# A change to a kernel

A Trainium2 kernel in Tile for eight cores. Each change is traced through the code before it is run; then its result is given, and at the end why.

## The inputs

From the reference program:

~~~python
kernel_name = 'mk_recurrent_d1_jaxref_r4_32292f'
~~~

The reference program's inputs, by name, type and shape, before any split over the cores:

~~~text
L0_attn_x: bfloat16 [1, 4096, 256]
L0_attn_ln_gamma: bfloat16 [256]
L0_attn_ln_beta: bfloat16 [256]
L0_attn_W_up: bfloat16 [256, 256]
L0_attn_b_up: bfloat16 [256]
L0_attn_conv_w: bfloat16 [128, 1, 3]
L0_attn_conv_b: bfloat16 [128]
L0_attn_W_delta: bfloat16 [128, 128]
L0_attn_b_delta: bfloat16 [128]
L0_attn_W_B: bfloat16 [128, 64]
L0_attn_W_C: bfloat16 [128, 64]
L0_attn_A_log: bfloat16 [128, 64]
L0_attn_D: bfloat16 [128]
L0_attn_W_down: bfloat16 [128, 256]
L0_attn_b_down: bfloat16 [256]
L0_ffn_gate: bfloat16 [256, 8]
L0_ffn_experts_w1: bfloat16 [8, 256, 1024]
L0_ffn_experts_w2: bfloat16 [8, 1024, 256]
L0_ffn_experts_w3: bfloat16 [8, 256, 1024]
~~~

## The kernel

This version passes the check below. Lines that stand in the diff are not repeated here, as marked.

~~~python
import numpy as np
import ml_dtypes
from contextlib import ExitStack
from concourse import mybir, bass
F = mybir.dt.float32
B = mybir.dt.bfloat16
U32 = mybir.dt.uint32
A = mybir.ActivationFunctionType
O = mybir.AluOpType
ET = mybir.EngineType
G = [list(range(8))]
CAP = 160
NE = 8
BF = ml_dtypes.bfloat16
EPS = 1e-5
def input_shard_spec():
    return {"L0_attn_A_log": (("core_a", "core_b", "hbm"), None)}
def _consts():
    ident = np.eye(128)
# ... lines 20 to 39 stand in the diff
    ).astype(np.float32)
    cf_d = nc.inline_tensor(fconst, name="cf32")
    mask_np = np.ones((8, 128), np.float32)
    mask_np[0] = 0
    mask_d = nc.inline_tensor(mask_np, name="hmask")
# ... lines 45 to 55 stand in the diff
        nc.vector.memset(xt[:, 1, :], 0.0)
        nc.vector.memset(xt[:, 5, :], 0.0)
        xr = x[0].rearrange("(p r q) h -> r q p h", p=4, r=8, q=128)
        xq = x[0].rearrange("(t q) h -> t q h", q=128)
        xh = x[0, 7 * 128:31 * 128].rearrange("(p r q) h -> r p q h", p=3, r=8, q=128)
        nc.sync.dma_start(out=xt[:, 0, :], in_=xr[bass.ds(pid, 1), :, 0, :].rearrange("o q h -> (o q) h"))
        nc.sync.dma_start(out=xt[0:2, 1, :], in_=xq[bass.ds((pid + 31) % 32, 1), 126:128, :].rearrange("o q h -> (o q) h"))
        nc.sync.dma_start(out=xt[:, 2:5, :], in_=xr[bass.ds(pid, 1), :, 1:4, :].rearrange("o q p h -> (o q) p h"))
        for p in range(3):
            nc.sync.dma_start(out=xt[2 * p:2 * p + 2, 5, :], in_=xh[bass.ds(pid, 1), p, 126:128, :].rearrange("o q h -> (o q) h"))
        hm = cp.tile([128, 1], F, name="hm")
        nc.sync.dma_start(out=hm[:], in_=mask_d[bass.ds(pid, 1), :].rearrange("o q -> q o"))
        wup = tp.tile([128, 2, 256], B, name="wup")
        nc.scalar.dma_start(out=wup[:], in_=ins["L0_attn_W_up"].rearrange("(k p) d -> p k d", p=128))
        gam = cp.tile([128, 2], B, name="gam")
        bet = cp.tile([128, 2], B, name="bet")
        bup = cp.tile([128, 2], B, name="bup")
        nc.scalar.dma_start(out=gam[:], in_=ins["L0_attn_ln_gamma"].rearrange("(k p) -> p k", p=128))
        nc.scalar.dma_start(out=bet[:], in_=ins["L0_attn_ln_beta"].rearrange("(k p) -> p k", p=128))
        nc.scalar.dma_start(out=bup[:], in_=ins["L0_attn_b_up"].rearrange("(k p) -> p k", p=128))
        cf = cp.tile([128, 138], F, name="cf")
        nc.gpsimd.dma_start(out=cf[:], in_=cf_d[:, :])
        identf = cf[:, 0:128]
        iota8 = cf[:, 128:136]
        slotid = cf[:, 136:138]
        vec = cp.tile([128, 6], B, name="vec")
        nc.scalar.dma_start(out=vec[:, 0:3], in_=ins["L0_attn_conv_w"].rearrange("d o k -> d (o k)"))
        for i, nm in enumerate(("L0_attn_conv_b", "L0_attn_b_delta", "L0_attn_D")):
            (nc.gpsimd if i else nc.scalar).dma_start(out=vec[:, 3 + i:4 + i], in_=ins[nm].rearrange("(p o) -> p o", o=1))
        wdl = cp.tile([128, 128], B, name="wdl")
        nc.gpsimd.dma_start(out=wdl[:], in_=ins["L0_attn_W_delta"][:, :])
        wb2 = cp.tile([128, 2, 64], B, name="wb2")
# ... lines 88 to 101 stand in the diff
        nc.sync.dma_start(out=alog[:], in_=ins["L0_attn_A_log"].rearrange("(j dd) n -> j (dd n)", dd=2))
        w1t, w3t, w2t = {}, {}, {}
        def load_w(e):
            w1t[e] = wp.tile([128, 2, 1024], B, name="w1", tag="w1")
            w3t[e] = wp.tile([128, 2, 1024], B, name="w3", tag="w3")
            w2t[e] = wp.tile([128, 8, 256], B, name="w2", tag="w2")
            nc.sync.dma_start(out=w1t[e][:], in_=ins["L0_ffn_experts_w1"][e].rearrange("(k p) i -> p k i", p=128))
            nc.sync.dma_start(out=w3t[e][:], in_=ins["L0_ffn_experts_w3"][e].rearrange("(k p) i -> p k i", p=128))
            nc.sync.dma_start(out=w2t[e][:], in_=ins["L0_ffn_experts_w2"][e].rearrange("(c p) h -> p c h", p=128))
        eps = cp.tile([128, 2], F, name="eps")
        nc.vector.memset(eps[:, 0:1], EPS)
        nc.vector.memset(eps[:, 1:2], EPS * EPS)
        for h in (wb2, wc2):
            nc.gpsimd.tensor_copy(out=h[:, 1, :], in_=h[:, 0, :])
        st6 = cp.tile([128, 6, 6], F, name="st6")
        mv = cp.tile([128, 6, 2], F, name="mv")
        lnw = cp.tile([128, 6], F, name="lnw")
        rs12 = cp.tile([128, 6], F, name="rs12")
        nb12 = cp.tile([128, 6], F, name="nb12")
        yn = tp.tile([128, 6, 256], F, name="yn")
        def ln(s0, s1):
            sl = slice(s0, s1)
# ... lines 124 to 135 stand in the diff
        wupg = cp.tile([128, 2, 256], B, name="wupg")
        for k in range(2):
            nc.vector.tensor_scalar(out=wupg[:, k, :], in0=wup[:, k, :], scalar1=gamf[:, k:k + 1], scalar2=None, op0=O.mult)
        pm = ps.tile([128, 2], F, name="pm", tag="M")
        for c in range(2):
            for k in range(2):
                nc.tensor.matmul(pm[:, c:c + 1], lhsT=wup[:, k, c * 128:(c + 1) * 128], rhs=bet[:, k:k + 1], start=k == 0, stop=k == 1)
        bias_up = cp.tile([128, 2], F, name="bias_up")
        nc.vector.tensor_tensor(out=bias_up[:], in0=pm[:], in1=bup[:], op=O.add)
        nc.vector.tensor_copy(out=vf[:], in_=vec[:])
        yn32 = tp.tile([128, 2, 4, 128], F, name="yn32")
        ub = cp.tile([128, 4, 128], B, name="ub")
# ... lines 148 to 154 stand in the diff
                for i, s in enumerate(slots):
                    nc.tensor.transpose(yT[k][:, i, 2:130], yn[:, s, k * 128:(k + 1) * 128], identf)
            ynb = cp.tile([128, 2, n, 130], B, name=f"ynb{g}")
# ... lines 158 to 163 stand in the diff
            lf = tp.tile([128, n, 130], F, name=f"lf{g}")
            nc.vector.tensor_scalar(out=lf[:], in0=lp[:], scalar1=bias_up[:, 0:1], scalar2=None, op0=O.add)
            if g == 0:
                nc.vector.tensor_scalar(out=lf[:, 0, 0:2], in0=lf[:, 0, 0:2], scalar1=hm[:], scalar2=None, op0=O.mult)
            c1 = tp.tile([128, n, 128], F, name=f"c1{g}")
            nc.vector.tensor_scalar(out=c1[:], in0=lf[:, :, 2:130], scalar1=vf[:, 2:3], scalar2=vf[:, 3:4], op0=O.mult, op1=O.add)
            nc.vector.scalar_tensor_tensor(out=c1[:], in0=lf[:, :, 1:129], scalar=vf[:, 1:2], in1=c1[:], op0=O.mult, op1=O.add)
            nc.vector.scalar_tensor_tensor(out=c1[:], in0=lf[:, :, 0:128], scalar=vf[:, 0:1], in1=c1[:], op0=O.mult, op1=O.add)
            eu = tp.tile([128, n, 128], F, name=f"eu{g}")
            nc.vector.tensor_scalar(out=eu[:], in0=c1[:], scalar1=-80.0, scalar2=None, op0=O.max)
            nc.scalar.activation(out=eu[:], in_=eu[:], func=A.Exp, scale=-1.0)
            nc.scalar.activation(out=eu[:], in_=eu[:], func=A.Ln, bias=1.0)
# ... lines 176 to 186 stand in the diff
            nc.scalar.activation(out=az[:], in_=az[:], func=A.Exp, scale=-1.0)
            nc.scalar.activation(out=az[:], in_=az[:], func=A.Ln, bias=1.0)
            dlf = tp.tile([128, n, 128], F, name=f"dlf{g}")
            nc.vector.tensor_scalar(out=dlf[:], in0=zd[:], scalar1=vf[:, 4:5], scalar2=0.0, op0=O.add, op1=O.max)
            b2l = tp.tile([128, n, 128], B, name=f"b2l{g}")
            nc.vector.tensor_copy(out=b2l[:], in_=bps[:])
            c2l = tp.tile([128, n, 128], B, name=f"c2l{g}")
            nc.scalar.activation(out=c2l[:], in_=cps[:], func=A.Copy)
            nc.vector.tensor_tensor(out=dlf[:], in0=dlf[:], in1=az[:], op=O.add)
            dul = tp.tile([128, n, 128], B, name=f"dul{g}")
            nc.vector.tensor_tensor(out=dul[:], in0=dlf[:], in1=u, op=O.mult)
# ... lines 198 to 236 stand in the diff
        rstd1 = cp.tile([128, 6], F, name="rstd1")
        std2 = cp.tile([128, 6], F, name="std2")
        nc.scalar.activation(out=lnv[:], in_=mv[:, :, 1], func=A.Ln, bias=eps[:, 0:1])
        nc.scalar.activation(out=rstd1[:], in_=lnv[:], func=A.Exp, scale=-0.5)
        nc.scalar.activation(out=std2[:], in_=lnw[:], func=A.Exp, scale=0.5)
        nc.vector.tensor_tensor(out=std2[:], in0=std2[:], in1=rstd1[:], op=O.mult)
        TS = [0, 2, 3, 4]
        lg = ps.tile([128, 4, 8], F, name="lg", tag="M")
        for p in range(4):
            for k in range(2):
                nc.tensor.matmul(lg[:, p, :], lhsT=yn32[:, k, p], rhs=gtf[:, k, :], start=k == 0, stop=k == 1)
        L = cp.tile([128, 4, 8], F, name="L")
        for p in range(4):
            nc.vector.tensor_scalar(out=L[:, p, :], in0=lg[:, p, :], scalar1=std2[:, TS[p]:TS[p] + 1], scalar2=None, op0=O.mult)
        m8 = cp.tile([128, 4, 8], F, name="m8")
        ix = cp.tile([128, 4, 8], U32, name="ix")
        for p in range(4):
            nc.vector.max(out=m8[:, p, :], in_=L[:, p, :])
            nc.vector.max_index(out=ix[:, p, :], in_max=m8[:, p, :], in_values=L[:, p, :])
        ixf = cp.tile([128, 4, 2], F, name="ixf")
        nc.vector.tensor_copy(out=ixf[:], in_=ix[:, :, 0:2])
        oh = [cp.tile([128, 4, 8], F, name=f"oh{i}") for i in range(2)]
        i8b = iota8.unsqueeze(1).broadcast_to((128, 4, 8))
        for i in range(2):
            nc.vector.tensor_tensor(out=oh[i][:], in0=i8b, in1=ixf[:, :, i:i + 1].broadcast_to((128, 4, 8)), op=O.is_equal)
        sel = cp.tile([128, 4, 8], B, name="sel")
        nc.vector.tensor_tensor(out=sel[:], in0=oh[0][:], in1=oh[1][:], op=O.add)
        dm = cp.tile([128, 4], F, name="dm")
        nc.vector.tensor_tensor(out=dm[:], in0=m8[:, :, 1], in1=m8[:, :, 0], op=O.subtract)
        w12 = cp.tile([128, 2, 4], F, name="w12")
        e2 = cp.tile([128, 4], F, name="e2")
        nc.scalar.activation(out=e2[:], in_=dm[:], func=A.Exp)
        nc.vector.tensor_scalar(out=w12[:, 0, :], in0=e2[:], scalar1=1.0, scalar2=None, op0=O.add)
        nc.vector.reciprocal(out=w12[:, 0, :], in_=w12[:, 0, :])
        nc.vector.tensor_tensor(out=w12[:, 1, :], in0=e2[:], in1=w12[:, 0, :], op=O.mult)
        for i in range(2):
            nc.vector.tensor_tensor(out=oh[i][:], in0=oh[i][:], in1=w12[:, i, :].unsqueeze(2).broadcast_to((128, 4, 8)), op=O.mult)
        tokw = cp.tile([128, 4, 8], F, name="tokw")
        nc.vector.tensor_tensor(out=tokw[:], in0=oh[0][:], in1=oh[1][:], op=O.add)
        pp = ps.tile([128, 4, 8], F, name="pp", tag="M")
        for p in range(4):
            for p2 in range(p + 1):
                nc.tensor.matmul(pp[:, p, :], lhsT=tri if p2 == p else ones, rhs=sel[:, p2, :], start=p2 == 0, stop=p2 == p)
        pos = cp.tile([128, 4, 8], F, name="pos")
        nc.vector.scalar_tensor_tensor(out=pos[:], in0=pp[:], scalar=1.0, in1=sel[:], op0=O.add, op1=O.mult)
        nc.vector.tensor_scalar(out=pos[:], in0=pos[:], scalar1=-1.0, scalar2=None, op0=O.add)
        posd = dp.tile([32, 128], B, name="posd")
        ptp = ps.tile([32, 128], F, name="ptp", tag="M")
# ... lines 285 to 293 stand in the diff
        for p in range(4):
            s = TS[p]
            nc.vector.tensor_scalar(out=xnb[:, p, :], in0=xt[:, s, :], scalar1=rstd1[:, s:s + 1], scalar2=nb1[:, s:s + 1], op0=O.mult, op1=O.add)
        tokwb = cp.tile([128, 4, 8], B, name="tokwb")
        nc.vector.tensor_copy(out=tokwb[:], in_=tokw[:])
        sr = cp.tile([128, 4, 128], B, name="sr")
        us = cp.tile([128, 4, 128], B, name="us")
        def right():
            rp = ps.tile([128, 4, 128], F, name="rp", tag="Gp", bufs=4)
            for g, (a, b) in enumerate(((0, 1), (1, 4))):
                for k in range(2):
                    nc.tensor.matmul(rp[:, a:b, :], lhsT=wupg[:, k, 128:256], rhs=yb[g][:, k, :, 2:130], start=k == 0, stop=k == 1)
            nc.scalar.activation(out=sr[:], in_=rp[:], func=A.Silu, bias=bias_up[:, 1:2])
# ... lines 307 to 314 stand in the diff
        def gather(e):
            P = sp.tile([128, 4, CAP], B, name="P", tag="P", bufs=2)
            for p in range(4):
                nc.vector.tensor_scalar(out=P[:, p, :], in0=iota, scalar1=pos[:, p, e:e + 1], scalar2=None, op0=O.is_equal)
            xgp = ps.tile([128, 2, CAP], F, name="xgp", tag="Gp", bufs=4)
            for hk in range(2):
                for p in range(4):
# ... lines 322 to 328 stand in the diff
                nc.tensor.matmul(wsp[:, 0:1], lhsT=P[:, p, 0:128], rhs=tokwb[:, p, e:e + 1], start=p == 0, stop=p == 3)
            for p in range(4):
                nc.tensor.matmul(wsp[:, 1:2], lhsT=P4[:, p].rearrange("p a b -> p (a b)"), rhs=tokwb[:, p, e:e + 1], start=p == 0, stop=p == 3)
            nc.vector.tensor_copy(out=wsf[:, e, :], in_=wsp[:])
            hid[e] = sp.tile([128, 8, CAP], B, name="hid", tag="hid", bufs=2)
        def unit(e, i):
            ics = UN[i]
            n = len(ics)
            gp = ps.tile([128, 3, CAP], F, name="gp", tag="Gp", bufs=4)
            up = ps.tile([128, 3, CAP], F, name="up", tag="Gp", bufs=4)
            for dst, w in ((gp, w1t[e]), (up, w3t[e])):
                for a, ic in enumerate(ics):
                    for k in range(2):
                        nc.tensor.matmul(dst[:, a, :], lhsT=w[:, k, ic * 128:(ic + 1) * 128], rhs=xg[e][:, k, :], start=k == 0, stop=k == 1)
            sg = sp.tile([128, 3, CAP], B, name="sg", tag="sg", bufs=2)
            nc.scalar.activation(out=sg[:, 0:n], in_=gp[:, 0:n], func=A.Silu)
            nc.vector.tensor_tensor(out=hid[e][:, ics[0]:ics[0] + n, :], in0=sg[:, 0:n], in1=up[:, 0:n], op=O.mult)
        def down(e):
            ep = ps.tile([128, 256], F, name="ep", tag="M")
            for ic in range(8):
                nc.tensor.matmul(ep[:], lhsT=hid[e][:, ic, 0:128], rhs=w2t[e][:, ic, :], start=ic == 0, stop=ic == 7)
            nc.scalar.activation(out=eo[:, e, 0, :], in_=ep[:], func=A.Copy, scale=wsf[:, e, 0:1])
            ep2 = ps.tile([128, 256], F, name="ep2", tag="M")
            for h in range(2):
                for c in range(4):
                    nc.tensor.matmul(ep2[32 * c:32 * c + 32, :], lhsT=hid[e][:, 4 * h + c, 128:160], rhs=w2t[e][:, 4 * h + c, :], start=h == 0, stop=h == 1, tile_position=(0, 32 * c))
# ... lines 355 to 362 stand in the diff
                for i in range(2):
                    p = 2 * p2 + i
                    for e in range(NE):
                        for b in range(2):
                            nc.tensor.matmul(fp[:, i, :], lhsT=PT[:, e, b, p, :], rhs=eo[:, e, b, :],
                                             start=(e == 0 and b == 0), stop=(e == NE - 1 and b == 1))
                nc.scalar.activation(out=gb[:, 2 * p2:2 * p2 + 2, :], in_=fp[:], func=A.Silu)
            bb = bdn[:].unsqueeze(1).broadcast_to((128, 4, 256))
            nc.gpsimd.tensor_tensor(out=base[:], in0=xnb[:], in1=bb, op=O.add)
# ... lines 372 to 424 stand in the diff
            nc.vector.tensor_tensor(out=gt[:], in0=gt[:], in1=us[:, p], op=O.add)
            op = ps.tile([128, 256], F, name="op", tag="M")
            nc.tensor.matmul(op[:], lhsT=gt[:], rhs=wdn[:], start=True, stop=True)
            of = sp.tile([128, 256], F, name="of", tag="of", bufs=2)
            nc.vector.tensor_tensor(out=of[:], in0=op[:], in1=gb[:, p, :], op=O.mult)
            ob = sp.tile([128, 256], B, name="ob", tag="ob", bufs=2)
            nc.vector.tensor_tensor(out=ob[:], in0=of[:], in1=base[:, p, :], op=O.add)
            ev = sp.tile([128, 8, 256], B, name="ev", tag="ev", bufs=2)
            with tc.collective(replica_groups=G, shared_outs=[ev[:]], sems=1) as cc:
# ... lines 434 to 470 stand in the diff
        for w in range(3):
            E(2)
            down(2 * w)
            load_w(2 * w + 3)
            E(1)
            R()
            down(2 * w + 1)
            if 2 * w + 4 < 8:
                load_w(2 * w + 4)
            E(1); R(); E(1); gather(2 * w + 2); R(); E(1); gather(2 * w + 3); R(); E(2); R()
            if w == 2:
                E(4)
# ... lines 483 to 489 stand in the diff
~~~

## The check

Each version is built for the chip and then run in the instruction-level simulator with its race detector on. The run must end, and the outputs must be finite and agree with the reference within bounds. A version can fail by a data race, a semaphore race, a deadlock, NaN or inf, wrong values, a read of memory that it has not written, or a refusal by the build. The simulator fills memory that was never written with NaN and refuses most reads of bytes that still belong to an earlier tile. Tile gives a tile its slot at its first write; tiles of one tag take their slots in the order in which the code first writes them, while other ready work may be reordered; a deadlock over slots is found when the kernel is built.

## Change 1, to the kernel above

~~~diff
--- before.py
+++ after.py
@@ -20,20 +20,21 @@
     tri = (np.arange(128)[:, None] < np.arange(128)[None, :]).astype(np.float64)
     ones = np.ones((128, 128))
     sely = np.zeros((128, 8, 16))
-    selb = np.zeros((128, 8, 128))
+    selb = np.zeros((64, 8, 128))
     for j in range(8):
         for dd in range(2):
             sely[dd * 64:(dd + 1) * 64, j, 2 * j + dd] = 1
-            for half in range(2):
-                selb[half * 16 + 2 * j + dd, j, dd * 64:(dd + 1) * 64] = 1
+            for q in range(4):
+                selb[q * 16 + 2 * j + dd, j, dd * 64:(dd + 1) * 64] = 1
     iota = np.broadcast_to(np.arange(CAP), (128, CAP))
-    return np.concatenate(
-        [ident, tri, ones, sely.reshape(128, -1), iota, selb.reshape(128, -1)], axis=1
-    ).astype(BF)
+    c = np.concatenate([ident, tri, ones, sely.reshape(128, -1), iota], axis=1)
+    return c.astype(BF), selb.reshape(64, -1).astype(BF)
 def kernel(tc, ins, outs):
     nc = tc.nc
     x = ins["L0_attn_x"]
-    cb_d = nc.inline_tensor(_consts(), name="cbf")
+    cb_np, selb_np = _consts()
+    cb_d = nc.inline_tensor(cb_np, name="cbf")
+    selb_d = nc.inline_tensor(selb_np, name="selbd")
     slot = np.stack([np.arange(128), 128 + np.arange(128) % 32], axis=1)
     fconst = np.concatenate(
         [np.eye(128), np.broadcast_to(np.arange(8), (128, 8)), slot], axis=1
@@ -45,11 +46,12 @@
     with ExitStack() as st:
         cp = st.enter_context(tc.sbuf_pool(name="cp", bufs=1))
         wp = st.enter_context(tc.sbuf_pool(name="wp", bufs=3))
+        xp = st.enter_context(tc.sbuf_pool(name="xp", bufs=1))
         fst = ExitStack()
         tp = fst.enter_context(tc.sbuf_pool(name="tp", bufs=1))
         ps = st.enter_context(tc.psum_pool(name="ps", bufs=1))
         dp = st.enter_context(tc.tile_pool(name="dr", bufs=1, space=bass.MemoryType.DRAM))
-        st.enter_context(tc.manual_schedule(engines={ET.Activation, ET.SP}))
+        st.enter_context(tc.manual_schedule(engines={ET.Activation, ET.SP, ET.Pool}))
         nc.scalar.preload_act_table_set("natural_log_exp_and_others")
         pid = nc.sync.partition_id()
         xt = cp.tile([128, 6, 256], B, name="xt")
@@ -88,14 +90,15 @@
         wc2 = cp.tile([128, 2, 64], B, name="wc2")
         nc.gpsimd.dma_start(out=wb2[:, 0, :], in_=ins["L0_attn_W_B"][:, :])
         nc.gpsimd.dma_start(out=wc2[:, 0, :], in_=ins["L0_attn_W_C"][:, :])
-        cb = cp.tile([128, 3 * 128 + 128 + CAP + 1024], B, name="cb")
+        selbt = cp.tile([64, 8, 128], B, name="selbt")
+        nc.sync.dma_start(out=selbt[:], in_=selb_d[:, :].rearrange("p (j c) -> p j c", j=8))
+        cb = cp.tile([128, 3 * 128 + 128 + CAP], B, name="cb")
         nc.sync.dma_start(out=cb[:], in_=cb_d[:, :])
         ident = cb[:, 0:128]
         tri = cb[:, 128:256]
         ones = cb[:, 256:384]
         sely = cb[:, 384:512].rearrange("p (j c) -> p j c", j=8)
         iota = cb[:, 512:512 + CAP]
-        selb = cb[0:32, 512 + CAP:].rearrange("p (j c) -> p j c", j=8)
         gtb = cp.tile([128, 2, 8], B, name="gtb")
         nc.sync.dma_start(out=gtb[:], in_=ins["L0_ffn_gate"].rearrange("(k p) e -> p k e", p=128))
         alog = tp.tile([8, 128], B, name="alog")
@@ -124,12 +127,15 @@
             for t in range(s0, s1):
                 nc.vector.bn_stats(out=st6[:, t, :], in_=xt[:, t, :])
                 nc.vector.bn_aggr(out=mv[:, t, :], in_=st6[:, t, :])
+        def ln2(s0, s1, eng):
+            sl = slice(s0, s1)
             nc.scalar.activation(out=lnw[:, sl], in_=mv[:, sl, 1], func=A.Ln, bias=eps[:, 1:2], scale=1.0 + EPS)
             nc.scalar.activation(out=rs12[:, sl], in_=lnw[:, sl], func=A.Exp, scale=-0.5)
             nc.vector.scalar_tensor_tensor(out=nb12[:, sl], in0=mv[:, sl, 0], scalar=-1.0, in1=rs12[:, sl], op0=O.mult, op1=O.mult)
             for t in range(s0, s1):
-                nc.vector.tensor_scalar(out=yn[:, t, :], in0=xt[:, t, :], scalar1=rs12[:, t:t + 1], scalar2=nb12[:, t:t + 1], op0=O.mult, op1=O.add)
+                eng.tensor_scalar(out=yn[:, t, :], in0=xt[:, t, :], scalar1=rs12[:, t:t + 1], scalar2=nb12[:, t:t + 1], op0=O.mult, op1=O.add)
         ln(0, 2)
+        ln2(0, 2, nc.vector)
         vf = cp.tile([128, 6], F, name="vf")
         gamf = cp.tile([128, 2], F, name="gamf")
         nc.vector.tensor_copy(out=gamf[:], in_=gam[:])
@@ -148,7 +154,8 @@
         yb, dlt, dud, dlt_c, dud_c = {}, [], [], {}, {}
         B2 = [cp.tile([128, 8, 128], B, name=f"B2_{p}") for p in range(4)]
         C2 = [cp.tile([128, 8, 128], B, name=f"C2_{p}") for p in range(4)]
-        def front(g, p0, n, slots, hs):
+        fr = {}
+        def front_up(g, p0, n, slots, hs):
             yT = [ps.tile([128, n, 130], F, name=f"yT{k}", tag="Gp", bufs=4) for k in range(2)]
             for k in range(2):
                 nc.tensor.transpose(yT[k][:, :, 0:2], yn[0:2 * n, hs, k * 128:(k + 1) * 128], identf[0:2 * n, 0:2 * n])
@@ -158,6 +165,10 @@
             yb[g] = ynb
             nc.vector.tensor_copy(out=ynb[:, 0], in_=yT[0][:])
             nc.scalar.activation(out=ynb[:, 1], in_=yT[1][:], func=A.Copy)
+            for k in range(2):
+                nc.scalar.activation(out=yn32[:, k, p0:p0 + n], in_=yT[k][:, :, 2:130], func=A.Copy)
+        def front_conv(g, p0, n):
+            ynb = yb[g]
             lp = ps.tile([128, n, 130], F, name="lp", tag="Gp", bufs=4)
             for k in range(2):
                 nc.tensor.matmul(lp[:], lhsT=wupg[:, k, 0:128], rhs=ynb[:, k], start=k == 0, stop=k == 1)
@@ -176,11 +187,13 @@
             nc.scalar.activation(out=eu[:], in_=eu[:], func=A.Exp, scale=-1.0)
             u = ub[:, p0:p0 + n, :]
             nc.vector.tensor_tensor(out=u, in0=c1[:], in1=eu[:], op=O.mult)
+        def front_delta(g, p0, n):
+            u = ub[:, p0:p0 + n, :]
             zd = ps.tile([128, n, 128], F, name="zd", tag="Gp", bufs=4)
             nc.tensor.matmul(zd[:], lhsT=wdl[:], rhs=u, start=True, stop=True)
-            bps = ps.tile([128, n, 128], F, name="bps", tag="dl", bufs=2)
+            bps = ps.tile([128, n, 128], F, name="bps", tag="M2", bufs=1)
             nc.tensor.matmul(bps[:], lhsT=wb2[:].rearrange("p a b -> p (a b)"), rhs=u, start=True, stop=True)
-            cps = ps.tile([128, n, 128], F, name="cps", tag="dl", bufs=2)
+            cps = ps.tile([128, n, 128], F, name="cps", tag="M", bufs=1)
             nc.tensor.matmul(cps[:], lhsT=wc2[:].rearrange("p a b -> p (a b)"), rhs=u, start=True, stop=True)
             az = tp.tile([128, n, 128], F, name=f"az{g}")
             nc.scalar.activation(out=az[:], in_=zd[:], func=A.Abs, bias=vf[:, 4:5])
@@ -198,39 +211,134 @@
             hl = tp.tile([128, 2, n, 128], B, name=f"hl{g}")
             nc.vector.tensor_copy(out=hl[:, 0], in_=dlf[:])
             nc.vector.tensor_tensor(out=hl[:, 1], in0=dlf[:], in1=hl[:, 0], op=O.subtract)
-            dl_t = cp.tile([32, n, 8, 128], B, name=f"dlt{g}")
-            du_t = dp.tile([16, n, 8, 128], B, name=f"dud{g}")
+            fr[g, 1] = (b2l, c2l, dul, hl)
+        exd = {}
+        for g, (p0, n) in enumerate(((0, 1), (1, 3))):
+            exd[g] = (cp.tile([64, n, 8, 128], B, name=f"dlt{g}"), dp.tile([16, n, 8, 128], B, name=f"dud{g}"))
             for i in range(n):
-                dlt_c[p0 + i] = (dl_t, i)
-                dud_c[p0 + i] = (du_t, i)
-            ps_ = list(range(p0, p0 + n))
-            outs_ = [dl_t[:], du_t[:]] + [B2[p][:] for p in ps_] + [C2[p][:] for p in ps_]
+                dlt_c[p0 + i] = (exd[g][0], i)
+                dud_c[p0 + i] = (exd[g][1], i)
+        def ex_outs(g, p0, n):
+            return [exd[g][0][:], exd[g][1][:]] + [B2[p][:] for p in range(p0, p0 + n)] + [C2[p][:] for p in range(p0, p0 + n)]
+        def ex_send(cc, g, p0, n):
+            dl_t, du_t = exd[g]
+            b2l, c2l, dul, hl = fr[g, 1]
             pat = "R (S a) q c -> S a q R c"
-            with tc.collective(replica_groups=G, shared_outs=outs_, sems=2 + 2 * n) as cc:
-                S = cc.sems
-                i0 = cc.remote_dma_broadcast_einops(du_t[:], dul[:], remote_sem=S[0], rearrange=pat)
-                i1 = cc.remote_dma_broadcast_einops(dl_t[0:16], hl[:, 0], remote_sem=S[1], rearrange=pat)
-                i1 += cc.remote_dma_broadcast_einops(dl_t[16:32], hl[:, 1], remote_sem=S[1], rearrange=pat)
-                ib, ic = [], []
-                for i, p in enumerate(ps_):
-                    ib.append(cc.remote_dma_broadcast_einops(B2[p][:], b2l[:, i], remote_sem=S[2 + 2 * i], repeat="R p c -> S p R c"))
-                    ic.append(cc.remote_dma_broadcast_einops(C2[p][:], c2l[:, i], remote_sem=S[3 + 2 * i], repeat="R p c -> S p R c"))
-                cc.wait_inc(S[0], i0, acquire=[du_t[:]])
-                cc.wait_inc(S[1], i1, acquire=[dl_t[:]])
-                for i, p in enumerate(ps_):
-                    cc.wait_inc(S[2 + 2 * i], ib[i], acquire=[B2[p][:]])
-                    cc.wait_inc(S[3 + 2 * i], ic[i], acquire=[C2[p][:]])
-            for i, s in enumerate(slots):
-                for k in range(2):
-                    nc.scalar.activation(out=yn32[:, k, p0 + i], in_=yT[k][:, i, 2:130], func=A.Copy)
-        front(0, 0, 1, [0], 1)
+            S = cc.sems
+            i0 = cc.remote_dma_broadcast_einops(du_t[:], dul[:], remote_sem=S[0], rearrange=pat)
+            i1 = 0
+            for q in range(4):
+                i1 += cc.remote_dma_broadcast_einops(dl_t[16 * q:16 * q + 16], hl[:, q % 2], remote_sem=S[1], rearrange=pat)
+            ib, ic = [], []
+            for i in range(n):
+                ib.append(cc.remote_dma_broadcast_einops(B2[p0 + i][:], b2l[:, i], remote_sem=S[2 + 2 * i], repeat="R p c -> S p R c"))
+                ic.append(cc.remote_dma_broadcast_einops(C2[p0 + i][:], c2l[:, i], remote_sem=S[3 + 2 * i], repeat="R p c -> S p R c"))
+            cc.wait_inc(S[0], i0, acquire=[du_t[:]])
+            cc.wait_inc(S[1], i1, acquire=[dl_t[:]])
+            for i in range(n):
+                cc.wait_inc(S[2 + 2 * i], ib[i], acquire=[B2[p0 + i][:]])
+                cc.wait_inc(S[3 + 2 * i], ic[i], acquire=[C2[p0 + i][:]])
+        with tc.collective(replica_groups=G, shared_outs=ex_outs(0, 0, 1), sems=4) as cc:
+            front_up(0, 0, 1, [0], 1)
+            front_conv(0, 0, 1)
+            ln(2, 6)
+            ln2(2, 6, nc.gpsimd)
+            front_delta(0, 0, 1)
+            ex_send(cc, 0, 0, 1)
         pa = ps.tile([128, 8], B, name="pa", tag="M")
         nc.tensor.transpose(pa[:, 0:8], alog[:], ident[0:8, 0:8])
         aneg = cp.tile([128, 8], F, name="aneg")
         nc.scalar.activation(out=aneg[:], in_=pa[:], func=A.Exp)
         nc.vector.tensor_scalar(out=aneg[:], in0=aneg[:], scalar1=-1.0, scalar2=None, op0=O.mult)
-        ln(2, 6)
-        front(1, 1, 3, [2, 3, 4], 5)
+        last = cp.tile([128, 8], F, name="last")
+        dub, dAs, ypsd, bs = {}, {}, {}, {}
+        def load_du(p, q):
+            du_t, i = dud_c[p]
+            t = xp.tile([128, 2, 1024], B, name="dub", tag="dub", bufs=4)
+            dub[p, q] = t
+            for dd in range(2):
+                src = du_t[:].rearrange("(j dd) q r c -> dd q j (r c)", dd=2)[dd:dd + 1, i, 2 * q:2 * q + 2, :]
+                nc.sync.dma_start(out=t[64 * dd:64 * dd + 64], in_=src.broadcast_to((64, 2, 1024)))
+        def ex(s):
+            p, j = divmod(s, 8)
+            dl_t, i = dlt_c[p]
+            dA = xp.tile([128, 1024], F, name="dA", tag="dA", bufs=7)
+            dAs[s] = dA
+            dls = [ps.tile([128, 512], F, name=f"dl{hh}", tag="dl" if hh == 0 else "M2") for hh in range(2)]
+            for hh in range(2):
+                nc.tensor.matmul(dls[hh][:], lhsT=selbt[32 * hh:32 * hh + 32, j, :], rhs=dl_t[32 * hh:32 * hh + 32, i, 4 * hh:4 * hh + 4, :],
+                                 start=True, stop=True, tile_position=(32 * hh, 0))
+            for hh in range(2):
+                nc.scalar.activation(out=dA[:, hh * 512:(hh + 1) * 512], in_=dls[hh][:], func=A.Exp, scale=aneg[:, j:j + 1])
+        def bstep(s):
+            p, j = divmod(s, 8)
+            b = xp.tile([128, 1024], B, name="b", tag="b", bufs=4)
+            bs[s] = b
+            nc.gpsimd.tensor_tensor(out=b[:], in0=B2[p][:].rearrange("p a b -> p (a b)"), in1=dub[p, j // 2][:, j % 2, :], op=O.mult)
+        def scan(s):
+            p, j = divmod(s, 8)
+            if j == 0:
+                ypsd[p] = ps.tile([128, 512], F, name="yps", tag="Y", bufs=1)
+            yps = ypsd[p]
+            h = xp.tile([128, 1024], B, name="h", tag="h", bufs=3)
+            nc.vector.tensor_tensor_scan(out=h[:], data0=dAs[s][:], data1=bs[s][:], initial=0.0 if p == 0 else last[:, j:j + 1], op0=O.mult, op1=O.add)
+            if p < 3:
+                nc.vector.tensor_copy(out=last[:, j:j + 1], in_=h[:, 1023:1024])
+            ch = xp.tile([128, 1024], B, name="ch", tag="ch", bufs=3)
+            eng = nc.gpsimd if s % 3 == 1 and s < 29 else nc.vector
+            eng.tensor_tensor(out=ch[:], in0=C2[p][:].rearrange("p a b -> p (a b)"), in1=h[:], op=O.mult)
+            for hh in range(2):
+                nc.tensor.matmul(yps[32 * hh:32 * hh + 16, :], lhsT=sely[:, j, :], rhs=ch[:, hh * 512:(hh + 1) * 512],
+                                 start=j == 0, stop=j == 7, tile_position=(0, 32 * hh))
+            if j == 7:
+                y = xp.tile([16, 8, 128], B, name="ysb", tag="ysb", bufs=1)
+                for hh in range(2):
+                    nc.vector.tensor_copy(out=y[:, 4 * hh:4 * hh + 4, :], in_=yps[32 * hh:32 * hh + 16, :].rearrange("p (a b) -> p a b", a=4))
+                ysb[p] = y
+        nex, nb, nsc, nl = [0], [0], [0], [0]
+        ysb, yT_in = {}, {}
+        def LD(k=1):
+            for _ in range(k):
+                if nl[0] < 16:
+                    load_du(nl[0] // 4, nl[0] % 4)
+                    nl[0] += 1
+        def E(k=1):
+            for _ in range(k):
+                if nex[0] < 32:
+                    ex(nex[0])
+                    nex[0] += 1
+        def bpre(k):
+            while nb[0] < min(32, k):
+                bstep(nb[0])
+                nb[0] += 1
+        def R():
+            s = nsc[0]
+            if s < 32:
+                bpre(s + 3)
+                scan(s)
+                nsc[0] += 1
+                if s % 8 == 1 and s > 8:
+                    send_y(s // 8 - 1)
+                if s % 2 == 1:
+                    LD()
+        def send_y(p):
+            yr = cp.tile([128, 128], B, name=f"yr{p}")
+            with tc.collective(replica_groups=G, shared_outs=[yr[:]], sems=1) as cc:
+                i = cc.remote_dma_broadcast_einops(yr[:], ysb[p][:], remote_sem=cc.sems[0], rearrange="R a S c -> S (R a) c")
+                cc.wait_inc(cc.sems[0], i, acquire=[yr[:]])
+            yT_in[p] = yr
+        load_w(0)
+        LD(4)
+        with tc.collective(replica_groups=G, shared_outs=ex_outs(1, 1, 3), sems=8) as cc:
+            front_up(1, 1, 3, [2, 3, 4], 5)
+            front_conv(1, 1, 3)
+            E(1)
+            bpre(2)
+            front_delta(1, 1, 3)
+            E(1)
+            bpre(3)
+            ex_send(cc, 1, 1, 3)
+        R()
         gtf = cp.tile([128, 2, 8], F, name="gtf")
         nc.vector.tensor_copy(out=gtf[:], in_=gtb[:])
         lnv = cp.tile([128, 6], F, name="lnv")
@@ -285,9 +393,7 @@
         nc.tensor.transpose(ptp[:], pos[:].rearrange("p a b -> p (a b)"), identf)
         ptb = cp.tile([32, 128], B, name="ptb")
         nc.vector.tensor_copy(out=ptb[:], in_=ptp[:])
-        nc.gpsimd.dma_start(out=posd[:], in_=ptb[:])
-        posB = cp.tile([128, 4, 8, 128], B, name="posB")
-        nc.gpsimd.dma_start(out=posB[:], in_=posd[:].rearrange("(o p e) c -> o p e c", o=1, p=4).broadcast_to((128, 4, 8, 128)))
+        nc.scalar.dma_start(out=posd[:], in_=ptb[:])
         nb1 = cp.tile([128, 6], F, name="nb1")
         nc.vector.scalar_tensor_tensor(out=nb1[:], in0=mv[:, :, 0], scalar=-1.0, in1=rstd1[:], op0=O.mult, op1=O.mult)
         xnb = cp.tile([128, 4, 256], B, name="xnb")
@@ -307,8 +413,8 @@
             nc.vector.scalar_tensor_tensor(out=us[:], in0=ub[:], scalar=vf[:, 5:6], in1=sr[:], op0=O.mult, op1=O.mult)
         fst.close()
         sp = st.enter_context(tc.sbuf_pool(name="sp", bufs=1, reuse_waits="tile"))
-        PT = cp.tile([128, NE, 2, 4, 128], B, name="PT")
-        eo = cp.tile([128, NE, 2, 256], B, name="eo")
+        PT = sp.tile([128, NE, 2, 4, 128], B, name="PT")
+        eo = sp.tile([128, NE, 2, 256], B, name="eo")
         wsf = cp.tile([128, NE, 2], F, name="wsf")
         xg, hid = {}, {}
         UN = [(0, 1, 2), (3, 4, 5), (6, 7)]
@@ -322,7 +428,7 @@
                     nc.tensor.matmul(xgp[:, hk, :], lhsT=xnb[:, p, hk * 128:(hk + 1) * 128], rhs=P[:, p, :], start=p == 0, stop=p == 3)
             xg[e] = sp.tile([128, 2, CAP], B, name="xg", tag="xg", bufs=2)
             nc.scalar.activation(out=xg[e][:], in_=xgp[:], func=A.Copy)
-            P4 = sp.tile([128, 4, 4, 32], B, name="P4", tag="P4", bufs=2)
+            P4 = sp.tile([128, 4, 4, 32], B, name="P4", tag="P4", bufs=1)
             nc.gpsimd.tensor_copy(out=P4[:], in_=P[:, :, 128:160].unsqueeze(2).broadcast_to((128, 4, 4, 32)))
             wsp = ps.tile([128, 2], F, name="wsp", tag="M")
             for p in range(4):
@@ -355,8 +461,8 @@
             nc.scalar.activation(out=eo[:, e, 1, :], in_=ep2[:], func=A.Copy, scale=wsf[:, e, 1:2])
             for b in range(2):
                 nc.vector.tensor_scalar(out=PT[:, e, b], in0=posB[:, :, e, :], scalar1=slotid[:, b:b + 1], scalar2=None, op0=O.is_equal)
-        gb = cp.tile([128, 4, 256], B, name="gb")
-        base = cp.tile([128, 4, 256], F, name="base")
+        gb = sp.tile([128, 4, 256], B, name="gb")
+        base = sp.tile([128, 4, 256], F, name="base")
         def combine():
             for p2 in range(2):
                 fp = ps.tile([128, 2, 256], F, name="fp", tag="Gp", bufs=4)
@@ -372,53 +478,6 @@
             nc.gpsimd.tensor_tensor(out=base[:], in0=base[:], in1=gb[:], op=O.mult)
             nc.gpsimd.tensor_tensor(out=base[:, 0:1], in0=base[:, 0:1], in1=xt[:, 0:1, :], op=O.add)
             nc.gpsimd.tensor_tensor(out=base[:, 1:4], in0=base[:, 1:4], in1=xt[:, 2:5, :], op=O.add)
-        last = cp.tile([128, 8], F, name="last")
-        dub, dAs, ypsd = {}, {}, {}
-        def load_du(p, q):
-            du_t, i = dud_c[p]
-            t = sp.tile([128, 2, 1024], B, name="dub", tag="dub", bufs=4)
-            dub[p, q] = t
-            for dd in range(2):
-                src = du_t[:].rearrange("(j dd) q r c -> dd q j (r c)", dd=2)[dd:dd + 1, i, 2 * q:2 * q + 2, :]
-                nc.sync.dma_start(out=t[64 * dd:64 * dd + 64], in_=src.broadcast_to((64, 2, 1024)))
-        def ex(s):
-            p, j = divmod(s, 8)
-            dl_t, i = dlt_c[p]
-            dA = sp.tile([128, 1024], F, name="dA", tag="dA", bufs=7)
-            dAs[s] = dA
-            for hh in range(2):
-                dl = ps.tile([128, 512], F, name="dl", tag="dl", bufs=2)
-                nc.tensor.matmul(dl[:], lhsT=selb[:, j, :], rhs=dl_t[:, i, 4 * hh:4 * hh + 4, :].rearrange("p a b -> p (a b)"), start=True, stop=True)
-                nc.scalar.activation(out=dA[:, hh * 512:(hh + 1) * 512], in_=dl[:], func=A.Exp, scale=aneg[:, j:j + 1])
-        def rest(s):
-            p, j = divmod(s, 8)
-            if j == 0:
-                ypsd[p] = ps.tile([128, 512], F, name="yps", tag="Y", bufs=1)
-            yps = ypsd[p]
-            b = sp.tile([128, 1024], B, name="b", tag="b", bufs=3)
-            nc.gpsimd.tensor_tensor(out=b[:], in0=B2[p][:].rearrange("p a b -> p (a b)"), in1=dub[p, j // 2][:, j % 2, :], op=O.mult)
-            h = sp.tile([128, 1024], B, name="h", tag="h", bufs=3)
-            nc.vector.tensor_tensor_scan(out=h[:], data0=dAs[s][:], data1=b[:], initial=0.0 if p == 0 else last[:, j:j + 1], op0=O.mult, op1=O.add)
-            if p < 3:
-                nc.gpsimd.tensor_copy(out=last[:, j:j + 1], in_=h[:, 1023:1024])
-            ch = sp.tile([128, 1024], B, name="ch", tag="ch", bufs=3)
-            eng = nc.gpsimd if s % 3 == 1 and s < 29 else nc.vector
-            eng.tensor_tensor(out=ch[:], in0=C2[p][:].rearrange("p a b -> p (a b)"), in1=h[:], op=O.mult)
-            for hh in range(2):
-                nc.tensor.matmul(yps[32 * hh:32 * hh + 16, :], lhsT=sely[:, j, :], rhs=ch[:, hh * 512:(hh + 1) * 512],
-                                 start=j == 0, stop=j == 7, tile_position=(0, 32 * hh))
-            if j == 7:
-                send_y(p, yps)
-        yT_in = {}
-        def send_y(p, yps):
-            y = sp.tile([16, 8, 128], B, name="ysb", tag="ysb", bufs=1)
-            for hh in range(2):
-                nc.vector.tensor_copy(out=y[:, 4 * hh:4 * hh + 4, :], in_=yps[32 * hh:32 * hh + 16, :].rearrange("p (a b) -> p a b", a=4))
-            yr = cp.tile([128, 128], B, name=f"yr{p}")
-            with tc.collective(replica_groups=G, shared_outs=[yr[:]], sems=1) as cc:
-                i = cc.remote_dma_broadcast_einops(yr[:], y[:], remote_sem=cc.sems[0], rearrange="R a S c -> S (R a) c")
-                cc.wait_inc(cc.sems[0], i, acquire=[yr[:]])
-            yT_in[p] = yr
         def final(p):
             gt = sp.tile([128, 128], B, name="gt", tag="gt", bufs=2)
             nc.vector.tensor_tensor(out=gt[:], in0=yT_in[p][:], in1=sr[:, p], op=O.mult)
@@ -434,37 +493,21 @@
                 i = cc.remote_dma_broadcast_einops(ev[:], ob[:], remote_sem=cc.sems[0], repeat="R p c -> S p R c")
                 cc.wait_inc(cc.sems[0], i, acquire=[ev[:]])
             nc.sync.dma_start(out=outs[0][0].rearrange("(p r q) h -> p q r h", p=4, r=8)[p], in_=ev[:])
-        load_w(0)
-        for q in range(4):
-            load_du(0, q)
         load_w(1)
+        posB = sp.tile([128, 4, 8, 128], B, name="posB")
+        nc.sync.dma_start(out=posB[:], in_=posd[:].rearrange("(o p e) c -> o p e c", o=1, p=4).broadcast_to((128, 4, 8, 128)))
         load_w(2)
         wdn = cp.tile([128, 256], B, name="wdn")
         nc.sync.dma_start(out=wdn[:], in_=ins["L0_attn_W_down"][:, :])
         bdn = cp.tile([128, 256], B, name="bdn")
         nc.sync.dma_start(out=bdn[:], in_=ins["L0_attn_b_down"].rearrange("(o h) -> o h", o=1).broadcast_to((128, 256)))
-        nex, nrest, nl = [0], [0], [4]
-        def E(k=1):
-            for _ in range(k):
-                if nex[0] < 32:
-                    ex(nex[0])
-                    nex[0] += 1
-        def R():
-            if nrest[0] < 32:
-                s = nrest[0]
-                rest(s)
-                nrest[0] += 1
-                if s % 2 == 1 and nl[0] < 16:
-                    load_du(nl[0] // 4, nl[0] % 4)
-                    nl[0] += 1
         def window(e0, first=False):
             if first:
                 right()
             R(); unit(e0, 0); unit(e0, 1)
             R(); unit(e0, 2); unit(e0 + 1, 0)
             R(); unit(e0 + 1, 1); unit(e0 + 1, 2)
-        E(6)
-        R()
+        E(4)
         gather(0)
         gather(1)
         window(0, True)
@@ -483,7 +526,8 @@
             window(2 * w + 2)
         down(6); R(); down(7); R()
         combine()
-        while nrest[0] < 32:
+        while nsc[0] < 32:
             R()
+        send_y(3)
         for p in range(4):
             final(p)
~~~

### Trace

1. Hunks in order.
- `selb` becomes a 64-row constant in its own DRAM tensor; `cb` loses 1024 columns.
- A new pool `xp` opens before `tp`, and Pool joins `manual_schedule`.
- `selbt` [64, 8, 128] is loaded on SP.
- `ln` splits off `ln2(s0, s1, eng)`.
- `front` becomes `front_up`, `front_conv`, `front_delta`, `ex_send`. `bps` moves to PSUM tag M2, `cps` to tag M.
- `dlt` grows to 64 partitions. The exchange bodies sit inside the collectives.
- Scan helpers move up. `bstep` is separate, `b` has 4 bufs, `dl` is one slot plus M2, and `last` is written on VectorE.
- `posd` is stored from Act, `posB` loaded on SP. `PT`, `eo`, `posB`, `gb`, `base` move to `sp`; `P4` gets one slot.
- `send_y` is delayed, and `send_y(3)` comes after the last loop.

2. PSUM banks. M 1, Gp 4, dl 1, M2 1, Y 1 give 8. Largest tiles: [128, 512] fp32 is 2048 bytes; `lp` with n = 3 is 1560. Each fits one bank, and the total is the 8 that exist.

3. SBUF at the end, in bytes per partition rounded to 32.
- `cp`: B2 and C2 16384, `dlt` 2048+6144, `xt` 3072, `selbt` 2048, `cb` 1088, `xnb` 2048, `ynb` 2112, `wupg`, `ub`, `sr`, `us`, `yr` 1024 each, the small ones about 4.6 KB: 44800.
- `wp`: 3 × 12288 = 36864.
- `xp`: dub 16384, dA 28672, b 8192, h 6144, ch 6144, ysb 2048 = 67584.
- `sp`: PT 16384, eo 8192, gb 2048, base 4096, posB 8192, P 2560, xg 1280, P4 1024, hid 5120, sg 1920, gt 512, of 2048, ob 1024, ev 8192 = 62592.

The sum is 211840. The Trainium skill's SBUF page gives about 208 KiB usable, so 1152 bytes remain. The net change is +2048 for `b` and −1024 for `P4`. `tp`, about 25 KB, is smaller than the `sp` that replaces it. It fits narrowly.

4. Does the split contraction in `ex` still sum hi and lo? `dl_t[16 * q:16 * q + 16]` gets `hl[:, q % 2]`, so rows 0–15 and 32–47 are hi, 16–31 and 48–63 lo. `selb[q * 16 + 2 * j + dd, ...] = 1` puts a one in each group. For hh = 1, rows 32–63 contract one hi and one lo row, which is the same sum as before. `S[1]` is awaited with `i1` summed over four broadcasts, so every row has landed.

5. Row tiles. The two matmuls use `tile_position=(32 * hh, 0)`, and operands start at partitions 0 and 32, matching. They may run together, and the PSUM page of the Trainium skill forbids different row tiles in one bank; the outputs are on tags dl and M2, two banks. The rhs is now [32, 4, 128] against an output [128, 512]; both stream 512 elements per partition in the same order. Whether the builder demands equal ranks is not shown, so this stays a small open risk.

6. Can M2 or M lock? M2 order is bps(0), ex0's half, bps(1), ex1's half. bps(0) is freed by the `b2l` copy, ex0's half by Act's Exp, which precedes `front_delta(1)`'s Act work; bps(1) by `b2l` again. M runs pm, cps(0), pa, cps(1), lg. cps is freed by the `c2l` Copy, pa by the Exp into `aneg`. Each release precedes the next acquisition in program order.

7. First group. `ln2(2, 6, nc.gpsimd)` reads `xt`, `rs12`, `nb12` and writes `yn`, all SBUF, so GpSimd may run it. It precedes `ex_send(cc, 0, 0, 1)` on Pool, while Act's Ln and Exp precede `front_delta(0)`. In the code `yn` slots 2–5 are written before `front_up(1)` transposes them, and Tile tracks `yn`.

8. Group 1's collective contains E(1) and `bpre(2)`. Does Pool wait there for something it sends later? `bstep(0)` needs B2[0] and dub[0, 0]; LD(4) reads group 0's `du_t`, whose wait is already past. For their data, group 1's sends depend on local data and group 0. Every core has the same order, so no cross-core cycle is visible.

9. Slots of `b`. Before scan(s), `bpre(s + 3)` issues up to b(s+2). s = 0: b0–b2, already made. s = 2: b4 takes b0's slot, freed by scan(0). s = 29: b31 takes b27's slot. Pool's `ch(s)` follows b(s+2) and needs scan(s), whose b(s) is earlier on Pool. No cycle.

10. Slots of `dub`. At s = 1, LD loads quarter 4 into quarter 0's slot, read by bstep(0) and (1), both issued. bstep(8) is issued at s = 6, well after. At s = 23 quarter 15 is loaded, and bstep(30) comes at s = 28. Every load precedes its first reader.

11. dA. Two E before R(0), then E(4): six exps and one scan, as before the change. Later, E counts 8 per w, so 6 + 24 = 30 and E(4) reaches 32. At most seven live tiles hold.

12. Delayed `send_y`. s = 9 sends p 0, s = 17 p 1, s = 25 p 2, and p 3 at the end. `ysb` has one slot: rewritten at s = 15, 23, 31, always after the preceding send is issued and behind its tracked read. `final(p)` finds every `yT_in[p]`.

13. Moved reads. `posB` is loaded after `load_w(1)` and before any `down`, from `posd` written by Act's DMA; Tile tracks that DRAM tile. `last` is written on VectorE before the next p's scan of that j reads it. `P4` with one slot makes gather(1)'s Pool copy wait for gather(0)'s `wsp` matmuls, which need nothing later on Pool.

14. `sp` lies over the closed `tp`, whose last readers include the sends of `hl` and `dul`. With `reuse_waits="tile"`, those of `sp`'s first writes that fall on their bytes still wait for them. Nothing after `fst.close()` names a `tp` tile: `right` uses `wupg`, `yb` and `ub` from `cp`.

15. Weighing: no fault follows from the printed lines. The riskiest new access is the pair of row-tiled matmuls, closed by `tag="dl" if hh == 0 else "M2"`. What remains is a build refusal, over the 1152 spare bytes or the rhs rank, or an unseen restriction on compute inside a collective. The forecast is that the version passes.

Verdict before the run: it passes the check (chance of passing: 71 in 100).

### Result

The version passed the check.

## Why change 1 passed

A near version deadlocked:

~~~text
concourse.bass_interp.DeadlockException: Deadlock detected!
Tile lp_319 (needed by I-320, InstMatmult from kernel.py::173) is waiting for a slot of tag 'Gp' of pool 'ps' (bufs=4); all of that tag's slots are held by yT0_207, yT0_306, yT1_208, yT1_307.
Tile dl0_368 (needed by I-370, InstMatmult from kernel.py::268) is waiting for a slot of tag 'dl' of pool 'ps' (bufs=1); all of that tag's slots are held by dl0_335.
If the tiles on a line above must be live at the same time, raise bufs= for their tag or give some of them another tag.
Core 0, ins I-321, InstMatmult from kernel.py::173 deadlocked waiting for instruction I-320, InstMatmult from kernel.py::173 to start in instruction I-321
[cut]
~~~

From that version to this one:

~~~diff
--- before.py
+++ after.py
@@ -166,5 +166,6 @@
             nc.vector.tensor_copy(out=ynb[:, 0], in_=yT[0][:])
             nc.scalar.activation(out=ynb[:, 1], in_=yT[1][:], func=A.Copy)
-            fr[g] = yT
+            for k in range(2):
+                nc.scalar.activation(out=yn32[:, k, p0:p0 + n], in_=yT[k][:, :, 2:130], func=A.Copy)
         def front_conv(g, p0, n):
             ynb = yb[g]
@@ -338,8 +339,4 @@
             bpre(3)
             ex_send(cc, 1, 1, 3)
-        for g, (p0, slots) in enumerate(((0, [0]), (1, [2, 3, 4]))):
-            for i, s in enumerate(slots):
-                for k in range(2):
-                    nc.scalar.activation(out=yn32[:, k, p0 + i], in_=fr[g][k][:, i, 2:130], func=A.Copy)
         R()
         gtf = cp.tile([128, 2, 8], F, name="gtf")
~~~

The place most likely to break is tag `Gp` (bufs=4). Through both fronts it serves, per group, two `yT` tiles, then `lp`, then `zd`. What keeps it right is the copy into `yn32` inside `front_up`: `nc.scalar.activation(out=yn32[:, k, p0:p0 + n], in_=yT[k][:, :, 2:130], func=A.Copy)`. With the two `ynb` copies, these are the last reads of `yT`, so both slots can be freed without any result of that group's `lp`.

The near version stored `fr[g] = yT` and made those copies only after group 1's `ex_send`. The message shows the result: `lp_319` waits for `Gp` while `yT0_207`, `yT1_208`, `yT0_306`, `yT1_307` hold all four slots. Their release needed ScalarE copies, and ScalarE is under `manual_schedule`. Group 1's `eu` Exp and Ln stand earlier on that engine and need `lp`. So the copies wait for `lp`, and `lp` waits for the copies.

The `dl0_368` line is likely a knock-on: `dl0_335` is released by an Exp that cannot be reached on the blocked ScalarE.

The rule, from the message: a tag's tiles needed live at once must not outnumber its bufs. The order on ScalarE is read from the code.

The trace in hindsight. No step decided it by the real risk: the slot order of `Gp` was never run. Step 2 counts its four banks, step 6 asks only "Can M2 or M lock?", and step 1 leaves out the moved `yn32` copies.

Step 3 is false at "`cb` 1088": (3 × 128 + 128 + 160) × 2 = 1344 bytes. With the step's other entries `cp` is 45056, the sum 212096, the rest about 700; "1152 bytes remain", repeated as "1152 spare bytes" in step 15, is wrong.

The result settles the open doubts for this checker: the rhs rank in step 5, the space in step 3, compute inside a collective in step 15. Step 8's "whose wait is already past" is wrong as put: `cc.wait_inc` by default runs nothing and holds no engine, and the later reads of `du_t` and `B2[0]` themselves wait for their counts. Its conclusion stands, since group 0's sends come earlier on Pool. Nothing here settles the chip; not run.

To carry over. When a change splits a stage whose PSUM tiles share a tag, list that tag's first writes over both groups in code order and check that each tile's last read, on an engine kept in code order, precedes every instruction there that depends on the tile waiting for its slot.
